# A change to a kernel

A Trainium2 kernel in raw Bass. Each change is traced through the code before it is run; then its result is given, and at the end why.

## The inputs

The reference program's inputs, by name, type and shape:

~~~text
x: float32 [100000, 48]
src: int32 [25000]
dst: int32 [25000]
edge_attr_40: float32 [25000, 40]
edge_weight: float32 [25000]
node_type_119: int32 [100000]
node_vec: float32 [100000]
L0_gnn_W1: float32 [48, 40]
L0_gnn_b1: float32 [48]
L0_gnn_W2: float32 [48, 48]
L0_gnn_b2: float32 [48]
L0_gnn_emb: float32 [119, 32]
L0_gnn_adaptW: float32 [32, 32]
L0_gnn_gamma: float32 [48]
L0_gnn_beta: float32 [48]
~~~

## The kernel

This version passes the check below. Parts that the changes do not touch are left out, as marked.

~~~python
from contextlib import ExitStack
import concourse.bass as bass
from concourse import mybir
ALU = mybir.AluOpType
ACT = mybir.ActivationFunctionType
BF16 = mybir.dt.bfloat16
F32 = mybir.dt.float32
I32 = mybir.dt.int32
AX_X = mybir.AxisListType.X
P = 128
N = 100000
H = 48
E = 25000
R_ATTR = 40
NZ = 119
G = 32
CUTOFF = 6.0
EPS = 1e-5
TOT_MIN = 1e-8
C = 4
EC = C * P
A = 2
B = C // A
NCH = -(-E // EC)
EPAD = NCH * EC
NT = NCH * C
RING = 4
PEEL = RING + 1
TG = 10
AHEAD = 13
TAIL = 4
ARING = 3
PACE = 3
BLOCKS = C * (C + 1) // 2
W = H + 2
S = H + 2
TRASH = N
LOADS = 10
PAD_ROW = N + 2 * P
SUM_J = 784
SUM_ROWS = P * SUM_J
CLEAR_J = 56
CLEARS = SUM_J // CLEAR_J
assert SUM_ROWS > PAD_ROW and SUM_J % CLEAR_J == 0
ZK = 4
ZR = ZK * P
ZW = -(-N // ZR)
NJ = N // P
REST = N - NJ * P
XJ = NJ + 1
CJ = 17
CA = 10
XP = 9
TRING = 4
NST = XJ // CJ
TPEEL = 10
assert (NST - TPEEL) % 12 == 0
ARENA = 14744
BK = 65
assert NST * CJ == XJ
XLOOP = (NCH - PEEL) * CJ
CLEAR_ROW = 700
SETUP_ROW = 680
FREE_PIECE = SETUP_ROW // CJ
SET_PHASE = 10
SET_VTS = 44
SET_TOTAL = 50
TRAIL = 9
FIRST = 13
OC = 12
OC_END = (8, 0)
GA = 9
ZRING = 3
UNROLL = 12
SPLIT = ((0, CA), (CA, CJ))
LAST = 6
def gnn_resnorm(nc, x, table, src_row, dst_col, src_col, weight, attr, z_rows, z_before, w1, b1, w2, emb_t, adapt_t,
                gamma, beta, out):
    sums = nc.dram_tensor("sums", (SUM_ROWS, S), F32, kind="Internal").ap()
    ctx = ExitStack()
    with ctx:
        def sb(name, shape, dt):
            return ctx.enter_context(nc.sbuf_tensor(name, shape, dt))
        def sem(name):
            return ctx.enter_context(nc.semaphore(name))
        def bank(name):
            return ctx.enter_context(nc.psum_tensor(name, [P, 512], F32))
        xc = sb("xc", [P, XJ, H], F32)
        late = xc[:, :, :].rearrange("p j k -> p (j k)")
        clear = late[:, CLEAR_ROW * H:CLEAR_ROW * H + CLEAR_J * S]
        assert CLEAR_ROW * H + CLEAR_J * S <= NJ * H
        def early(n, at, dt=F32, parts=P):
            a = late[0:parts, SETUP_ROW * H + at:SETUP_ROW * H + at + n]
            assert SETUP_ROW * H + at + n <= CLEAR_ROW * H
            return a if dt == F32 else a.bitcast(dt)
        srci = early(NT, 0, I32)
        embs, vts = early(NZ, NT, parts=G), early(NZ, NT + NZ, parts=G)
# ... lines 98 to 101 left out
        def carve(n, dt=F32, parts=P):
            size = n if dt != BF16 else -(-n // 2)
            at[0] += size
            assert at[0] <= ARENA
            a = arena[0:parts, at[0] - size:at[0]]
            return (a if dt == F32 else a.bitcast(dt))[:, 0:n]
        def carve3(j, k, dt=F32, parts=P):
            return carve(j * k, dt, parts).rearrange("p (j k) -> p j k", k=k)
        row = [carve(EC, I32) for _ in range(RING)]
# ... lines 111 to 153 left out
        xg_at = at[0]
        xg = carve3(XJ, 1)
        at[0] = 0
        agg_all = carve3(TRING * CJ, S)
        agg_t = [agg_all[:, q * CJ:(q + 1) * CJ, :] for q in range(TRING)]
        y_t = [carve3(CJ, H) for _ in range(TRING)]
        z_t = [carve3(CJ, H) for _ in range(TRING)]
        sq = carve3(2 * CJ, H)
        vsum = [carve3(CJ, 1) for _ in range(TRING)]
        assert at[0] <= xg_at
        gam = sb("gam", [P, 1, H], F32)
        bet = sb("bet", [P, 1, H], F32)
        bsum = sb("bsum", [P, 1, 1], F32)
        eps = sb("eps", [P, 1], F32)
        spare = sb("spare", [P, 1], F32)
        identf = sb("identf", [P, P], F32)
        mean_w = sb("mean_w", [P, P], F32)
        ones = sb("ones", [BK, P], BF16)
        bet_k = sb("bet_k", [BK, 1, H], BF16)
        ss = sb("ss", [P, 2 * CJ, 1], F32)
        sd = sb("sd", [P, 2 * CJ, 1], F32)
        rs = [sb(f"rs{n}", [P, 2 * CJ, 1], F32) for n in range(2)]
        bet_part = sb("bet_part", [P, 1, H], BF16)
        ps = [ctx.enter_context(nc.psum_tensor(f"ps{n}", [P, 2, 512], F32)) for n in range(4)]
        p_type, p_hid = ps[0][:, 0, :], ps[0][:, 1, :]
        p_gate, p_pair = ps[1][:, 0, :], ps[1][:, 1, :]
        p_agg = ps[2][:, 0, :]
        p_gx = ps[2][:, 1, 0:XP * H].rearrange("p (j k) -> p j k", k=H)
        p_xs = ps[2][:, 1, XP * H:XP * H + CJ].rearrange("p (j k) -> p j k", k=1)
        p_ms = ps[2][:, 1, XP * H + CJ:XP * H + CJ + C].rearrange("p (j k) -> p j k", k=1)
        p_gc = ps[2][:, 1, 512 - H:512].rearrange("p (j k) -> p j k", k=H)
        assert XP * H + CJ + C <= 512 - H
        p_look = [ps[3][:, n, :] for n in range(2)]
        p_z = ps
        p_gam = ps[ZRING][:, 0, 64:64 + H].rearrange("p (j k) -> p j k", j=1)
        p_rm = ps[ZRING][:, 0, 128:128 + 2 * CJ].rearrange("p (j k) -> p j k", k=1)
        p_vr = ps[ZRING][:, 1, 64:64 + 2 * CJ].rearrange("p (j k) -> p j k", k=1)
        p_vx = [ps[ZRING][:, 1, 128 + 64 * n:128 + 64 * n + 2 * CJ].rearrange("p (j k) -> p j k", k=1) for n in range(2)]
        p_rt = [ps[ZRING][:, n, 0:2 * CJ].rearrange("p (j k) -> p j k", k=1) for n in range(2)]
        s_w = sem("s_w")
        s_x = sem("s_x")
        s_xp = [sem(f"s_xp{r}") for r in range(RING)]
        s_clear = sem("s_clear")
        s_zero = sem("s_zero")
# ... lines 198 to 201 left out
        s_sc = sem("s_sc")
# ... lines 203 to 227 left out
        s_moved = sem("s_moved")
        s_idx = sem("s_idx")
        s_m1 = sem("s_m1")
        s_m2 = sem("s_m2")
        s_msg = sem("s_msg")
        s_ag = sem("s_ag")
        s_ev = sem("s_ev")
        s_xs = sem("s_xs")
        s_xd = sem("s_xd")
        s_gx = sem("s_gx")
        s_xg = sem("s_xg")
        s_gm = sem("s_gm")
        s_mv = sem("s_mv")
        s_agg = [sem(f"s_agg{q}") for q in range(TRING)]
        s_out = [sem(f"s_out{q}") for q in range(TRING)]
        s_rm, s_rt, s_t, s_y, s_q1, s_q2, s_ss, s_sd, s_rs, s_u, s_v, s_vs, s_z, s_o, s_op = (
            sem(n) for n in ("s_rm", "s_rt", "s_t", "s_y", "s_q1", "s_q2", "s_ss", "s_sd", "s_rs", "s_u", "s_v", "s_vs",
                             "s_z", "s_o", "s_op"))
        s_gam, s_vd = sem("s_gam"), sem("s_vd")
        s_vr, s_vx = sem("s_vr"), sem("s_vx")
        block = ctx.enter_context(nc.Block())
        def nth(c, first, ring, each):
            if isinstance(c, int):
                return (c // ring + 1) * each
            return (c - first % ring) * (each // ring) + each
        def row_z(q, a, b):
            n = int(a >= CA)
            return p_z[q][:, n, (a - n * CA) * H:(b - n * CA) * H].rearrange("p (j k) -> p j k", k=H)
        def outs(f):
            return OC_END[f - NST] if f >= NST - 2 else OC
        def turns(eng, body):
            for n in range(TPEEL):
                body(n, n, lambda lag, n=n: n >= lag)
            with eng.Fori(0, (NST - TPEEL) // UNROLL - 1) as i:
                for k in range(UNROLL):
                    body(i * UNROLL + (TPEEL + k), TPEEL + k, lambda lag: True)
            for n in range(NST - UNROLL, NST + LAST):
                body(n, n, lambda lag, n=n: n - lag < NST)
        @block.sync
        def _(sp):
# ... lines 268 to 270 left out
            def load(c):
                r = c % RING
                if c >= RING:
                    sp.wait_ge(s_mask, c - (RING - 1))
                    sp.wait_ge(s_ab, c - (RING - 1))
                    sp.wait_ge(s_g1, c - (RING - 1))
                sp.dma_start(row[r][:, :], src_row[c:c + 1, :].partition_broadcast(P).rearrange("p a k -> p (a k)")).then_inc(s_row[r], 16)
                sp.dma_start(att[r], attr[c:c + 1].rearrange("a r k -> (a r) k")).then_inc(s_row[r], 16)
# ... lines 279 to 283 left out
            sp.wait_ge(s_clear, 2)
            sp.wait_ge(s_w, 16 * LOADS)
            sp.wait_ge(s_src, 16)
            for n in range(2):
                sp.dma_start(sums_p[:, n * CLEAR_J * S:(n + 1) * CLEAR_J * S], clear).then_inc(s_zero, 16)
            for c in range(2, RING):
                load(c)
            for n in range(2, CLEARS):
                sp.dma_start(sums_p[:, n * CLEAR_J * S:(n + 1) * CLEAR_J * S], clear).then_inc(s_zero, 16)
            for k in range(NCH - PEEL):
                if k >= PACE:
                    sp.wait_ge(s_pool, k - PACE + 1)
                if k + RING < NCH:
                    load(k + RING)
                if k == FREE_PIECE:
                    sp.wait_ge(s_zero, 16 * CLEARS)
                    sp.wait_ge(s_set, SET_TOTAL)
                lo = k * CJ
                sp.dma_start(xc[:, lo:lo + CJ, :], x_v[:, lo:lo + CJ, :]).then_inc(s_xp[k % RING], 16)
            load(NCH - 1)
            sp.wait_ge(s_xpad, 1)
            sp.dma_start(xc[:, XLOOP:NJ, :], x_v[:, XLOOP:NJ, :]).then_inc(s_x, 16)
            sp.dma_start(xc[0:REST, NJ, :], x[NJ * P:N, :]).then_inc(s_x, 16)
            sums_v = sums[0:NJ * P, :].rearrange("(p j) c -> p j c", p=P)
            out_v = out[0:NJ * P, :].rearrange("(p j) c -> p j c", p=P)
            sp.wait_ge(s_sc, NCH * 64)
            sp.wait_ge(s_gp, NCH)
            sp.wait_ge(s_ag, NCH)
            def fetch(k, f):
                q = f % TRING
                if f >= TRING:
                    sp.wait_ge(s_t, k - (TRING - 1))
                    sp.wait_ge(s_vr, k - (TRING - 1))
                for a, b in ((0, CJ // 2), (CJ // 2, CJ)):
                    sp.dma_start(agg_t[q][:, a:b, :], sums_v[:, bass.ds(k * CJ + a, b - a), :]).then_inc(s_agg[q], 16)
            def store(k, f):
                sp.wait_ge(s_o, k + 1)
                sp.wait_ge(s_op, k + 1)
                sp.dma_start(out_v[:, bass.ds(k * CJ, CJ), :], z_t[f % TRING]).then_inc(s_out[f % TRING], 16)
            first = FIRST
            for k in range(first):
                fetch(k, k)
                if k >= TRAIL:
                    store(k - TRAIL, k - TRAIL)
            last = NST - 1
            assert (last - first) % TRING == 0
            with sp.Fori(0, (last - first) // TRING) as i:
                for k in range(TRING):
                    fetch(i * TRING + (first + k), first + k)
                    store(i * TRING + (first + k - TRAIL), first + k - TRAIL)
            q = last % TRING
            sp.wait_ge(s_t, last - (TRING - 1))
            sp.wait_ge(s_vr, last - (TRING - 1))
            sp.dma_start(agg_t[q][:, 0:CJ - 1, :], sums_v[:, last * CJ:NJ, :]).then_inc(s_agg[q], 16)
            sp.dma_start(agg_t[q][0:REST, CJ - 1, :], sums[NJ * P:N, :]).then_inc(s_agg[q], 16)
            for k in range(last - TRAIL, last):
                store(k, k)
            sp.wait_ge(s_op, NST)
            sp.dma_start(out_v[:, last * CJ:NJ, :], z_t[q][:, 0:CJ - 1, :]).then_inc(s_out[q], 16)
            sp.dma_start(out[NJ * P:N, :], z_t[q][0:REST, CJ - 1, :]).then_inc(s_out[q], 16)
            for r in range(TRING):
                sp.wait_ge(s_out[r], 16 * (1 + len(range(r, NST, TRING)) + (r == q)))
        @block.gpsimd
        def _(pool):
            nc.gpsimd.memset(ident[:, :], 0.0).then_inc(s_cst, 1)
            nc.gpsimd.memset(flip[:, :], -1.0).then_inc(s_cst, 1)
            nc.gpsimd.iota(lane[:, :], [[0, 1]], base=0, channel_multiplier=-1,
                           allow_small_or_imprecise_dtypes=True).then_inc(s_cst, 1)
            nc.gpsimd.iota(types[:, :], [[2, NZ]], base=0, channel_multiplier=0,
                           allow_small_or_imprecise_dtypes=True).then_inc(s_cst, 1)
            nc.gpsimd.iota(trash[:, :].rearrange("p (g b) -> p g b", b=2), [[0, NT // 2], [P, 2]], base=TRASH,
                           channel_multiplier=1, allow_small_or_imprecise_dtypes=True).then_inc(s_cst, 1)
            nc.gpsimd.iota(nodes[:, :], [[1, ZW]], base=0, channel_multiplier=0,
                           allow_small_or_imprecise_dtypes=True).then_inc(s_cst, 1)
            nc.gpsimd.iota(edge[:, :], [[-P * ZW, ZK]], base=0, channel_multiplier=-ZW,
                           allow_small_or_imprecise_dtypes=True).then_inc(s_cst, 1)
            pool.wait_ge(s_cst, 7)
            nc.gpsimd.affine_select(out=flip[:, :], in_=flip[:, :], compare_op=ALU.not_equal, fill=1.0,
                                    base=0, pattern=[[P, ZK]], channel_multiplier=1).then_inc(s_cst, 1)
            nc.gpsimd.affine_select(out=ident[:, :], in_=ident[:, :], compare_op=ALU.not_equal, fill=1.0,
                                    base=0, pattern=[[-1, P]], channel_multiplier=1).then_inc(s_cst, 1)
            pool.wait_ge(s_tri, 1)
            nc.gpsimd.affine_select(out=tri[:, (C - 1) * P:C * P], in_=tri[:, (C - 1) * P:C * P], compare_op=ALU.is_ge, fill=0.0,
                                    base=0, pattern=[[-1, P]], channel_multiplier=1).then_inc(s_cst, 1)
            def gather(g):
                c, t = g // C, g % C
                r = c % TG
                if g == 0:
                    pool.wait_ge(s_col, 16)
                if t == 0 and c >= TG:
                    pool.wait_ge(s_msg, c - (TG - 1))
                pool.indirect_dma_start(tg[r][:, t, :], None, table, bass.IndirectOffsetOnAxis(
                    ap=cols[:, g:g + 1], axis=0)).then_inc(s_tg[r], 16)
            def scatter(c):
                r, q = c % RING, c % ARING
                pool.wait_ge(s_ev, c + 1)
                pool.wait_ge(s_idx, c + 1)
                if c == 0:
                    pool.wait_ge(s_zero, 16 * CLEARS)
                else:
                    pool.wait_ge(s_sc, c * 16 * C)
                pool.sem_inc(s_pool, 1)
                for t in range(C):
                    pool.indirect_dma_start(sums, bass.IndirectOffsetOnAxis(ap=idx[r][:, t:t + 1], axis=0),
                                            agg[q][:, t, :], None, compute_op=ALU.add).then_inc(s_sc, 16)
            first = AHEAD * C
            for g in range(first):
                gather(g)
            spread = NCH - TAIL
            for c in range(NCH):
                scatter(c)
                if c < spread:
                    for g in range(first + (NT - first) * c // spread, first + (NT - first) * (c + 1) // spread):
                        gather(g)
            def turn_t(n, f, on):
                if on(1):
                    k, q = n - 1, (f - 1) % TRING
                    pool.wait_ge(s_t, k + 1)
                    nc.gpsimd.tensor_tensor(y_t[q], y_t[q], xc[:, bass.ds(k * CJ, CJ), :], ALU.add).then_inc(s_y, 1)
                if on(3):
                    k, q = n - 3, (f - 3) % TRING
                    pool.wait_ge(s_u, k + 1)
                    nc.gpsimd.tensor_tensor(y_t[q][:, 0:GA, :], y_t[q][:, 0:GA, :], gam[:, :, :].broadcast_to([P, GA, H]),
                                            ALU.mult).then_inc(s_v, 1)
                if on(2):
                    k, q = n - 2, (f - 2) % TRING
                    pool.wait_ge(s_rs, n - 1)
                    nc.gpsimd.tensor_tensor(y_t[q], y_t[q], rs[f % 2][:, 0:CJ, :].broadcast_to([P, CJ, H]),
                                            ALU.mult).then_inc(s_u, 1)
            turns(pool, turn_t)
        @block.scalar
        def _(act):
# ... lines 416 to 423 left out
            act.dma_start(gam[:, 0, :], gamma.partition_broadcast(P).rearrange("p a k -> p (a k)")).then_inc(s_w, 16)
            act.dma_start(bet[:, 0, :], beta.partition_broadcast(P).rearrange("p a k -> p (a k)")).then_inc(s_w, 16)
            act.wait_ge(s_set, SET_PHASE)
            nc.scalar.activation(tf[:, :], ph[:, :], ACT.Sin, scale=6.283185).then_inc(s_sin, 1)
            act.wait_ge(s_w, 16 * LOADS)
            act.wait_ge(s_set, SET_TOTAL)
            def compare(c, f, ks):
                if 0 in ks:
                    act.wait_ge(s_row[f % RING], nth(c, f, RING, 32))
                    if f >= 2:
                        act.wait_ge(s_look, 2 * (c - 1))
                for k in ks:
                    last = nc.scalar.activation(above[f % 2][:, k, :], row[f % RING], ACT.Sign, bias=edge[:, k:k + 1])
                if ZK - 1 in ks:
                    last.then_inc(s_ab, 1)
            def one_hot(c, f):
                act.wait_ge(s_bc, c + 1)
                nc.scalar.activation(apart, p_type[:, 0:EC], ACT.Abs, bias=lane).then_inc(s_apart, 1)
                act.wait_ge(s_apart, c + 1)
                if f >= 1:
                    act.wait_ge(s_aa, c)
                nc.scalar.activation(onehot, apart, ACT.Relu, scale=-1.0, bias=1.0).then_inc(s_oh, 1)
            def layer(c, f):
                act.wait_ge(s_g1, c + 1)
                if f >= 1:
                    act.wait_ge(s_g2, c)
                nc.scalar.activation(hid[0:A * H, :], p_hid[0:A * H, 0:B * P], ACT.Silu, bias=b1s).then_inc(s_si, 1)
            def gates(c, f):
                act.wait_ge(s_g2, c + 1)
                act.wait_ge(s_wb, c + 1)
                if f >= 1:
                    act.wait_ge(s_m1, c)
                for t in range(C):
                    last = nc.scalar.activation(gated[:, t, :], p_gate[:, t * H:(t + 1) * H], ACT.Identity,
                                                scale=wj_a[:, t:t + 1], bias=wb_a[:, t:t + 1])
                last.then_inc(s_gp, 1)
            def evacuate(c, f):
                act.wait_ge(s_ag, c + 1)
                if f >= ARING:
                    act.wait_ge(s_sc, (c - (ARING - 1)) * 16 * C)
                nc.scalar.activation(agg[f % ARING], p_agg[:, 0:C * S].rearrange("p (t k) -> p t k", k=S),
                                     ACT.Copy).then_inc(s_ev, 1)
            def turn(c, f, more=True):
                if more:
                    compare(c + 1, f + 1, (0, 1))
                    one_hot(c + 1, f + 1)
                    layer(c + 1, f + 1)
                    compare(c + 1, f + 1, (2,))
                gates(c, f)
                if f >= 1:
                    evacuate(c - 1, f - 1)
                if more:
                    compare(c + 1, f + 1, (3,))
# ... lines 477 to 484 left out
            def scaled(f, h, a, b):
                q = f % TRING
                for j in range(a, b):
                    last = nc.scalar.activation(z_t[q][:, j, :], row_z(f % ZRING, j, j + 1)[:, 0, :], ACT.Copy,
                                                scale=rs[h][:, CJ + j, :])
                return last
            def turn_t(n, f, on):
                if on(6):
                    act.wait_ge(s_rs, n - 2)
                    act.wait_ge(s_out[(f - 6) % TRING], nth(n - 6, f - 6, TRING, 16))
                    act.wait_ge(s_op, n - 5)
                    if f < NST + 5:
                        scaled(f - 6, (f - 1) % 2, 0, outs(f - 6)).then_inc(s_o, 1)
                if on(2) or on(5):
                    a, b = 0 if on(2) else CJ, 2 * CJ if on(5) else CJ
                    act.wait_ge(s_ss, n - 1)
                    if f >= 3:
                        act.wait_ge(s_rs, n - 2)
                    nc.scalar.activation(sd[:, a:b, :], ss[:, a:b, :], ACT.Sqrt, scale=1.0 / H, bias=eps[:, :]).then_inc(s_sd, 1)
                if on(4):
                    k, q = n - 4, (f - 4) % TRING
                    act.wait_ge(s_z, k + 1)
                    for a, b in SPLIT:
                        last = nc.scalar.activation(sq[:, CJ + a:CJ + b, :], row_z((f - 4) % ZRING, a, b), ACT.Square)
                    last.then_inc(s_q2, 1)
                if on(1):
                    k, q = n - 1, (f - 1) % TRING
                    act.wait_ge(s_y, k + 1)
                    nc.scalar.activation(sq[:, 0:CJ, :], y_t[q], ACT.Square).then_inc(s_q1, 1)
            turns(act, turn_t)
        @block.vector
        def _(dve):
            done = [0]
            def link(ins):
                done[0] += 1
                ins.then_inc(s_set, 1)
                dve.wait_ge(s_set, done[0])
            V = nc.vector
            V.memset(tri[:, :], 1.0).then_inc(s_tri, 1)
            V.memset(clear[:, 0:CLEAR_J * S // 2], 0.0).then_inc(s_clear, 1)
            V.memset(xc[:, NJ, :], 0.0).then_inc(s_xpad, 1)
            link(V.memset(eps[:, :], EPS))
            V.memset(clear[:, CLEAR_J * S // 2:CLEAR_J * S], 0.0).then_inc(s_clear, 1)
# ... lines 528 to 532 left out
            link(V.tensor_copy(tf[:, :], ti[:, :]))
            link(V.scalar_tensor_tensor(ph[:, :], ph[:, :], 0.25, tf[:, :], ALU.add, ALU.subtract))
            link(V.tensor_scalar(tf[:, :], ph[:, :], 0.5, None, ALU.is_gt))
            link(V.tensor_tensor(ph[:, :], ph[:, :], tf[:, :], ALU.subtract))
            link(V.tensor_scalar(tf[:, :], ph[:, :], -0.5, None, ALU.is_lt))
            link(V.tensor_tensor(ph[:, :], ph[:, :], tf[:, :], ALU.add))
            assert done[0] == SET_PHASE
            link(V.tensor_copy(srcf[:, :], srci[:, :]))
            dve.wait_ge(s_cst, 10)
            link(V.memset(ones[:, :], 1.0))
            link(V.tensor_copy(identf[:, :], ident[:, :]))
            link(V.tensor_scalar(mean_w[:, :], ident[:, :], -1.0 / H, None, ALU.mult))
            dve.wait_ge(s_sin, 1)
            link(V.tensor_scalar(zcol[:, :], srcf[:, :], 1.0 / ZW, None, ALU.mult))
            link(V.tensor_copy(ti[:, :], zcol[:, :]))
            link(V.tensor_copy(ph[:, :], ti[:, :]))
            link(V.scalar_tensor_tensor(zcol[:, :], ph[:, :], -float(ZW), srcf[:, :], ALU.mult, ALU.add))
            link(V.tensor_scalar(ph[:, :], zcol[:, :], 0.0, float(ZW), ALU.is_lt, ALU.mult))
            link(V.tensor_tensor(zcol[:, :], zcol[:, :], ph[:, :], ALU.add))
            link(V.tensor_scalar(ph[:, :], zcol[:, :], float(ZW), float(ZW), ALU.is_ge, ALU.mult))
            link(V.tensor_tensor(zcol[:, :], zcol[:, :], ph[:, :], ALU.subtract))
            link(V.tensor_scalar(edge[:, :], edge[:, :], 0.5, None, ALU.add))
            for k in range(ZK):
                link(V.scalar_tensor_tensor(zdiff[:, k, :], z_bef[:, k, :], flip[:, k:k + 1], z_own[:, k, :], ALU.mult, ALU.add))
            link(V.tensor_tensor(trash[:, :], trash[:, :], srcf[:, :], ALU.subtract))
            link(V.reduce_sum(bsum[:, :, :], gam[:, :, :], axis=AX_X))
            link(V.scalar_tensor_tensor(p_gc, bsum[:, :, :].broadcast_to([P, 1, H]), -1.0 / H, gam[:, :, :], ALU.mult, ALU.add))
            link(V.reduce_sum(bsum[:, :, :], bet[:, :, :], axis=AX_X))
            link(V.scalar_tensor_tensor(bet[:, :, :], bsum[:, :, :].broadcast_to([P, 1, H]), -1.0 / H, bet[:, :, :], ALU.mult, ALU.add))
            link(V.memset(bet_k[:, :, :], 0.0))
            for n in range(3):
                link(V.tensor_copy(bet_part[:, :, :], bet[:, :, :]))
                link(V.tensor_copy(bet_k[32 * n:32 * n + 1, :, :], bet_part[32 * n:32 * n + 1, :, :]))
                if n < 2:
                    link(V.tensor_tensor(bet[:, :, :], bet[:, :, :], bet_part[:, :, :], ALU.subtract))
            link(V.tensor_scalar(tf[:, :], tf[:, :], 0.5, 0.5, ALU.mult, ALU.add))
            link(V.scalar_tensor_tensor(cw[:, :], wt[:, :], CUTOFF, tf[:, :], ALU.is_lt, ALU.mult))
            dve.wait_ge(s_vt, 1)
            link(V.tensor_copy(vts[:, :], p_hid[0:G, 0:NZ]))
            s_vts = done[0]
            dve.wait_ge(s_pair0, 1)
            link(V.tensor_copy(prest[:, :], p_pair[0:NZ, 0:NZ]))
            for n in range(3):
                link(V.tensor_copy(pair[n][:, :], prest[:, :]))
                if n < 2:
                    link(V.tensor_tensor(prest[:, :], prest[:, :], pair[n][:, :], ALU.subtract))
            assert done[0] == SET_TOTAL and s_vts == SET_VTS
            def partner(c, f):
                dve.wait_ge(s_tg[f % TG], (c // TG + 1) * 64)
                if f >= 1:
                    dve.wait_ge(s_bc, c)
                V.tensor_copy(zb, tg[f % TG][:, :, H + 1].bitcast(I32)).then_inc(s_zb, 1)
            def select(c, f, g):
                dve.wait_ge(s_look, c * 2 + (g + 1))
                for b in range(2):
                    t = 2 * g + b
                    last = V.scalar_tensor_tensor(p_look[g][:, b * ZW:(b + 1) * ZW], nodes[:, :], zcol[:, bass.ds(c * C + t, 1)],
                                                  p_look[g][:, b * ZW:(b + 1) * ZW], ALU.is_equal, ALU.mult,
                                                  accum_out=z2[:, t:t + 1])
                last.then_inc(s_found, 1)
            def compare(c, f, g):
                q, r = f % 2, f % RING
                if g == 0:
                    dve.wait_ge(s_row[r], nth(c, f, RING, 32))
                    if f >= 2:
                        dve.wait_ge(s_ag, c - 1)
# ... lines 599 to 605 left out
                if g == 1:
                    last.then_inc(s_mask, 1)
            def project(lo, n, m, part, done=None):
                if part == 0:
                    dve.wait_ge(s_xd, n + 1)
                    dve.wait_ge(s_mv, done)
                    if m > n:
                        dve.wait_ge(s_xg, 2 * m)
                    V.tensor_tensor(p_gx, xc[:, bass.ds(lo, XP), :], p_gc.broadcast_to([P, XP, H]), ALU.mult).then_inc(s_gx, 1)
                elif part == 1:
                    dve.wait_ge(s_gx, 2 * m + 1)
                    V.reduce_sum(xg[:, bass.ds(lo, XP), :], p_gx, axis=AX_X).then_inc(s_xg, 1)
                elif part == 2:
                    dve.wait_ge(s_xg, 2 * m + 1)
                    V.tensor_tensor(p_gx[:, 0:CJ - XP, :], xc[:, bass.ds(lo + XP, CJ - XP), :],
                                    p_gc.broadcast_to([P, CJ - XP, H]), ALU.mult).then_inc(s_gx, 1)
                else:
                    dve.wait_ge(s_gx, 2 * m + 2)
                    V.reduce_sum(xg[:, bass.ds(lo + XP, CJ - XP), :], p_gx[:, 0:CJ - XP, :], axis=AX_X).then_inc(s_xg, 1)
            def chunk(c, f, more=True):
                r, w = f % RING, f % TG
                held = f >= PEEL
                n = c - PEEL
                if more:
                    partner(c + 1, f + 1)
                select(c, f, 0)
                if held:
                    project(n * CJ, n, n, 0, c)
                compare(c, f, 0)
# ... lines 635 to 639 left out
                dve.wait_ge(s_aa, c + 1)
                dve.wait_ge(s_found, c * 2 + 2)
                for t in range(C):
                    last = V.scalar_tensor_tensor(p_pair[:, t * NZ:(t + 1) * NZ], types[:, :], z2[:, t:t + 1],
                                                  p_pair[:, t * NZ:(t + 1) * NZ], ALU.is_equal, ALU.mult,
                                                  accum_out=adapt[:, t:t + 1])
                last.then_inc(s_ad, 1)
                if held:
                    project(n * CJ, n, n, 3)
                if f >= 1:
                    dve.wait_ge(s_gp, c)
                V.tensor_tensor(wj_a[:, :], cw[:, bass.ds(c * C, C)], tg[w][:, :, H], ALU.mult).then_inc(s_wj, 1)
                dve.wait_ge(s_wj, c + 1)
                dve.wait_ge(s_ad, c + 1)
                V.tensor_tensor(wb_a[:, :], wj_a[:, :], adapt[:, :], ALU.mult).then_inc(s_wb, 1)
                piece = f >= PEEL - 1 and more
                if piece:
                    lo = (c - (PEEL - 1)) * CJ
                    dve.wait_ge(s_xp[f % RING], (c // RING) * 16)
                    V.reduce_sum(p_xs, xc[:, bass.ds(lo, CJ), :], axis=AX_X).then_inc(s_xs, 1)
                compare(c, f, 1)
                dve.wait_ge(s_mask, c + 1)
                V.scalar_tensor_tensor(moved[:, :], cnt[:, :], 1.5, trash[:, bass.ds(c * C, C)],
                                       ALU.is_gt, ALU.mult).then_inc(s_moved, 1)
                dve.wait_ge(s_gp, c + 1)
                V.tensor_tensor(msg[:, :, :], gated[:, :, :], tg[w][:, :, 0:H], ALU.mult).then_inc(s_m1, 1)
                dve.wait_ge(s_moved, c + 1)
                if f >= RING:
                    dve.wait_ge(s_sc, (c - (RING - 1)) * 16 * C)
                V.tensor_tensor(idx[r][:, :], moved[:, :], srcf[:, bass.ds(c * C, C)], ALU.add).then_inc(s_idx, 1)
                if f >= 1:
                    dve.wait_ge(s_ag, c)
# ... lines 672 to 675 left out
                if f >= 1:
                    dve.wait_ge(s_mv, c)
                V.tensor_tensor(p_gx[:, 0:C, :], msg[:, :, :], p_gc.broadcast_to([P, C, H]), ALU.mult).then_inc(s_gm, 1)
                V.reduce_sum(p_ms, msg[:, :, :], axis=AX_X).then_inc(s_m2, 1)
                if piece:
                    dve.wait_ge(s_xs, c - (PEEL - 2))
                    V.scalar_tensor_tensor(xc[:, bass.ds(lo, CJ), :], p_xs.broadcast_to([P, CJ, H]), -1.0 / H,
                                           xc[:, bass.ds(lo, CJ), :], ALU.mult, ALU.add).then_inc(s_xd, 1)
                dve.wait_ge(s_gm, c + 1)
                V.reduce_sum(rhs[:, :, H + 1:S], p_gx[:, 0:C, :], axis=AX_X).then_inc(s_mv, 1)
                dve.wait_ge(s_m2, c + 1)
                V.scalar_tensor_tensor(rhs[:, :, 0:H], p_ms.broadcast_to([P, C, H]), -1.0 / H,
                                       msg[:, :, :], ALU.mult, ALU.add).then_inc(s_msg, 1)
            partner(0, 0)
            for c in range(NCH - 1):
                chunk(c, c)
            chunk(NCH - 1, NCH - 1, more=False)
            dve.wait_ge(s_x, 32)
            lo = XLOOP
            V.reduce_sum(xsum[:, :, :], xc[:, lo:XJ, :], axis=AX_X).then_inc(s_xs, 1)
            dve.wait_ge(s_xs, NCH - PEEL + 1)
            V.scalar_tensor_tensor(xc[:, lo:XJ, :], xsum[:, :, :].broadcast_to([P, XJ - lo, H]), -1.0 / H,
                                   xc[:, lo:XJ, :], ALU.mult, ALU.add).then_inc(s_xd, 1)
            for i in range(2):
                for part in range(4):
                    project(XLOOP + i * CJ, NCH - PEEL, NCH - PEEL + i, part, NCH)
            def turn_t(n, f, on):
                single = on(0) and f < 2
                fresh = f % 2 == 1 and on(-1)
                pair = f >= 2 and f % 2 == 0 and on(0)
                def total(k, g, a, b):
                    r = (g - g % 2) % TRING
                    for i in range(a, b):
                        dve.wait_ge(s_agg[r + i], nth(k, g, TRING, 32))
                    if g >= 1:
                        dve.wait_ge(s_rt, k)
                    V.tensor_scalar(p_rm[:, a * CJ:b * CJ, :], agg_all[:, (r + a) * CJ:(r + b) * CJ, H:H + 1], TOT_MIN, None,
                                    ALU.max).then_inc(s_rm, b - a)
                def invert(k, g, a, b):
                    h = g // 2 % 2
                    dve.wait_ge(s_rm, k + (b - a))
                    if g >= 4:
                        dve.wait_ge(s_t, k - 2)
                        dve.wait_ge(s_vr, k - 2)
                    V.reciprocal(p_rt[h][:, a * CJ:b * CJ, :], p_rm[:, a * CJ:b * CJ, :]).then_inc(s_rt, b - a)
                def column(k, g, a, b):
                    r, h = (g - g % 2) % TRING, g // 2 % 2
                    dve.wait_ge(s_rt, k + (b - a))
                    if g >= 1:
                        dve.wait_ge(s_vx, k)
                    V.tensor_tensor(p_vr[:, a * CJ:b * CJ, :], agg_all[:, (r + a) * CJ:(r + b) * CJ, H + 1:S],
                                    p_rt[h][:, a * CJ:b * CJ, :], ALU.mult).then_inc(s_vr, b - a)
                def projected(k, g, a, b):
                    h = g // 2 % 2
                    dve.wait_ge(s_vr, k + (b - a))
                    if g == 0:
                        dve.wait_ge(s_xg, 2 * (NCH - PEEL + 2))
                    if g >= 4:
                        dve.wait_ge(s_vs, k - 2)
                    V.tensor_tensor(p_vx[h][:, a * CJ:b * CJ, :], xg[:, bass.ds(k * CJ, (b - a) * CJ), :],
                                    p_vr[:, a * CJ:b * CJ, :], ALU.add).then_inc(s_vx, b - a)
                if single:
                    total(n, f, f, f + 1)
                    invert(n, f, f, f + 1)
                def sums():
                    if on(2) or on(5):
                        a, b = 0 if on(2) else CJ, 2 * CJ if on(5) else CJ
                        if on(2):
                            dve.wait_ge(s_q1, n - 1)
                        if on(5):
                            dve.wait_ge(s_q2, n - 4)
                        if f >= 3:
                            dve.wait_ge(s_sd, n - 2)
                        V.reduce_sum(ss[:, a:b, :], sq[:, a:b, :], axis=AX_X).then_inc(s_ss, 1)
                def product():
                    if on(0):
                        q, h, i = f % TRING, f // 2 % 2, f % 2
                        dve.wait_ge(s_rt, n + 1)
                        if f >= TRING:
                            dve.wait_ge(s_z, n - (TRING - 1))
                        V.tensor_tensor(y_t[q], agg_t[q][:, :, 0:H],
                                        p_rt[h][:, i * CJ:(i + 1) * CJ, :].broadcast_to([P, CJ, H]), ALU.mult).then_inc(s_t, 1)
                        if f == 1:
                            V.tensor_copy(p_gam, gam[:, :, :]).then_inc(s_gam, 1)
# ... lines 760 to 780 left out
                if on(5):
                    k, q = n - 5, (f - 5) % TRING
                    dve.wait_ge(s_rs, n - 1)
                    dve.wait_ge(s_out[q], nth(k, f - 5, TRING, 16))
                    o = outs(f - 5)
                    for a, b in SPLIT:
# ... lines 787 to 814 left out
        def _(pe):
            mm = nc.tensor.matmul
            pe.wait_ge(s_w, 16 * LOADS)
            mm(p_hid[0:G, 0:NZ], adps[:, :], embs[:, :], start=True, stop=True).then_inc(s_vt, 1)
            pe.wait_ge(s_set, SET_VTS)
            mm(p_pair[0:NZ, 0:NZ], vts[:, :], embs[:, :], start=True, stop=True).then_inc(s_pair0, 1)
            pe.wait_ge(s_set, SET_TOTAL)
            pe.wait_ge(s_cst, 10)
            def spread(c, f):
                pe.wait_ge(s_zb, c + 1)
                if f >= 1:
                    pe.wait_ge(s_apart, c)
                for t in range(C):
                    last = mm(p_type[:, t * P:(t + 1) * P], zb[:, t:t + 1].broadcast_to([P, P]), ident[:, :],
                              start=True, stop=True)
                last.then_inc(s_bc, 1)
            def layer1(c, f):
                pe.wait_ge(s_row[f % RING], nth(c, f, RING, 32))
                if f >= 1:
                    pe.wait_ge(s_si, c)
                pe.sem_inc(s_pe, 1)
                mm(p_hid[0:A * H, 0:B * P], w1s, att[f % RING], start=True, stop=True).then_inc(s_g1, 1)
            def pairs(c, f):
                pe.wait_ge(s_oh, c + 1)
                if f >= 1:
                    pe.wait_ge(s_ad, c)
                for t in range(C):
                    for n in range(3):
                        last = mm(p_pair[:, t * NZ:(t + 1) * NZ], onehot[0:NZ, t * P:(t + 1) * P], pair[n],
                                  start=(n == 0), stop=(n == 2))
                last.then_inc(s_aa, 1)
            def layer2(c, f):
                pe.wait_ge(s_si, c + 1)
                if f >= 1:
                    pe.wait_ge(s_gp, c)
                for b in range(B):
                    last = mm(p_gate[:, b * A * H:(b + 1) * A * H], hid[:, b * P:(b + 1) * P], w2s,
                              start=True, stop=True)
                last.then_inc(s_g2, 1)
            def lookup(c, f):
                pe.wait_ge(s_ab, c + 1)
                for g in range(2):
                    if f >= 1:
                        pe.wait_ge(s_found, 2 * c - (1 - g))
                    for b in range(2):
                        t = 2 * g + b
                        for k in range(ZK):
                            last = mm(p_look[g][:, b * ZW:(b + 1) * ZW], above[f % 2][:, k, t * P:(t + 1) * P],
                                      zdiff[:, k, :], start=(k == 0), stop=(k == ZK - 1))
                    last.then_inc(s_look, 1)
            def group(c, f):
                pe.wait_ge(s_msg, c + 1)
                if f >= 1:
                    pe.wait_ge(s_ev, c)
                mk = mask[f % 2]
                for k in range(C):
                    for t in range(k, C):
                        o = (t * (t + 1) // 2 + k) * P
                        last = mm(p_agg[:, k * S:(k + 1) * S], mk[:, o:o + P], rhs[:, t, :], start=(t == k), stop=(t == C - 1))
                last.then_inc(s_ag, 1)
            def turn(c, f, more=True):
                if more:
                    spread(c + 1, f + 1)
                    layer1(c + 1, f + 1)
                if f >= 1:
                    group(c - 1, f - 1)
                if more:
                    pairs(c + 1, f + 1)
                    layer2(c + 1, f + 1)
                    lookup(c + 1, f + 1)
# ... lines 885 to 888 left out
            lookup(0, 0)
            for c in range(NCH - 1):
                turn(c, c)
            turn(NCH - 1, NCH - 1, more=False)
            group(NCH - 1, NCH - 1)
            def turn_t(n, f, on):
                if not on(4):
                    return
                k, q, w = n - 4, (f - 4) % TRING, (f - 4) % ZRING
                if f - 4 >= ZRING:
                    pe.wait_ge(s_o, k - (ZRING - 1))
                    pe.wait_ge(s_op, k - (ZRING - 1))
                    pe.sem_inc(s_pe, 1)
                for a, b in SPLIT:
                    mm(row_z(w, a, b), ones[:, :], bet_k[:, :, :].broadcast_to([BK, b - a, H]), start=True, stop=False)
                    mm(row_z(w, a, b), identf[:, :], xc[:, bass.ds(k * CJ + a, b - a), :], start=False, stop=False)
                pe.wait_ge(s_vs, k + 1)
                pe.sem_inc(s_pe, 1)
                for a, b in SPLIT:
                    mm(row_z(w, a, b), mean_w[:, :], vsum[q][:, a:b, :].broadcast_to([P, b - a, H]), start=False, stop=False)
                pe.wait_ge(s_v, k + 1)
                pe.wait_ge(s_vd, k + 1)
                pe.sem_inc(s_pe, 1)
                for a, b in SPLIT:
                    last = mm(row_z(w, a, b), identf[:, :], y_t[q][:, a:b, :], start=False, stop=True)
                last.then_inc(s_z, 1)
            turns(pe, turn_t)
def kernel(x, src, dst, edge_attr_40, edge_weight, node_type_119, node_vec, L0_gnn_W1, L0_gnn_b1, L0_gnn_W2, L0_gnn_b2,
           L0_gnn_emb, L0_gnn_adaptW, L0_gnn_gamma, L0_gnn_beta):
# ... lines 918 to 920 left out
    def padded(a, fill):
        rows = np.full((EPAD - E,) + a.shape[1:], fill, a.dtype)
        return np.concatenate([np.asarray(a), rows])
# ... lines 924 to 938 left out
    arrays = {
# ... lines 940 to 950 left out
        "in_b1": np.tile(np.asarray(L0_gnn_b1), A).reshape(A * H, 1),
# ... lines 952 to 959 left out
    args = [nc.dram_tensor(k, a.shape, mybir.dt.from_np(a.dtype), kind="ExternalInput").ap() for k, a in arrays.items()]
    out = nc.dram_tensor("out", (N, H), F32, kind="ExternalOutput").ap()
# ... lines 962 to 965 left out
~~~

## The check

Each version is built for the chip and then run in the instruction-level simulator with its race detector on. The run must end, and the outputs must be finite and agree with the reference within bounds. A version can fail by a data race, a semaphore race, a deadlock, NaN or inf, wrong values, a read of memory that it has not written, or a refusal by the build. The simulator fills memory that was never written with NaN and refuses most reads of bytes that still belong to an earlier tile. The race detector takes semaphore waits and drains, with what follows from them, as order. Queue order serves between TensorE's matmuls and transposes, except in the row-tile case below; on another engine it does not order a compute instruction's write after an earlier compute instruction's read, whatever the distance. It also counts as data races, when nothing orders them, two engines on one PSUM bank and 32-partition quadrant, reads included; two matmuls from different row tiles of one tiling mode into one bank and quadrant; and two Pool instructions in which different Q7 cores both read or both write the same 16 partitions, the cores being counted from each operand's start partition. A wait on an engine's compute instruction covers its earlier compute instructions. Most reads of SBUF or PSUM bytes last written under another tensor's name are refused, padding included.

## Change 1, to the kernel above

~~~diff
--- before.py
+++ after.py
@@ -52,30 +52,34 @@
 CA = 10
 XP = 9
 TRING = 4
+QRING = 2
+KEPT = 5
+SHIFT = 7
+PIECES = NCH - PEEL + 1
 NST = XJ // CJ
 TPEEL = 10
 assert (NST - TPEEL) % 12 == 0
 ARENA = 14744
-BK = 65
 assert NST * CJ == XJ
 XLOOP = (NCH - PEEL) * CJ
 CLEAR_ROW = 700
 SETUP_ROW = 680
 FREE_PIECE = SETUP_ROW // CJ
 SET_PHASE = 10
-SET_VTS = 44
-SET_TOTAL = 50
+SET_VTS = 34
+SET_TOTAL = 40
 TRAIL = 9
 FIRST = 13
 OC = 12
 OC_END = (8, 0)
-GA = 9
+GA = 8
 ZRING = 3
 UNROLL = 12
 SPLIT = ((0, CA), (CA, CJ))
 LAST = 6
 def gnn_resnorm(nc, x, table, src_row, dst_col, src_col, weight, attr, z_rows, z_before, w1, b1, w2, emb_t, adapt_t,
                 gamma, beta, out):
+    plain = nc.dram_tensor("plain", (P * XJ, H), F32, kind="Internal").ap()
     sums = nc.dram_tensor("sums", (SUM_ROWS, S), F32, kind="Internal").ap()
     ctx = ExitStack()
     with ctx:
@@ -160,6 +164,7 @@
         z_t = [carve3(CJ, H) for _ in range(TRING)]
         sq = carve3(2 * CJ, H)
         vsum = [carve3(CJ, 1) for _ in range(TRING)]
+        x_q = [carve3(CJ, H) for _ in range(QRING)]
         assert at[0] <= xg_at
         gam = sb("gam", [P, 1, H], F32)
         bet = sb("bet", [P, 1, H], F32)
@@ -168,12 +173,9 @@
         spare = sb("spare", [P, 1], F32)
         identf = sb("identf", [P, P], F32)
         mean_w = sb("mean_w", [P, P], F32)
-        ones = sb("ones", [BK, P], BF16)
-        bet_k = sb("bet_k", [BK, 1, H], BF16)
         ss = sb("ss", [P, 2 * CJ, 1], F32)
         sd = sb("sd", [P, 2 * CJ, 1], F32)
         rs = [sb(f"rs{n}", [P, 2 * CJ, 1], F32) for n in range(2)]
-        bet_part = sb("bet_part", [P, 1, H], BF16)
         ps = [ctx.enter_context(nc.psum_tensor(f"ps{n}", [P, 2, 512], F32)) for n in range(4)]
         p_type, p_hid = ps[0][:, 0, :], ps[0][:, 1, :]
         p_gate, p_pair = ps[1][:, 0, :], ps[1][:, 1, :]
@@ -234,6 +236,9 @@
         s_ev = sem("s_ev")
         s_xs = sem("s_xs")
         s_xd = sem("s_xd")
+        s_xw = [sem(f"s_xw{r}") for r in range(RING)]
+        s_xb = sem("s_xb")
+        s_xq = [sem(f"s_xq{r}") for r in range(QRING)]
         s_gx = sem("s_gx")
         s_xg = sem("s_xg")
         s_gm = sem("s_gm")
@@ -290,6 +295,13 @@
                 load(c)
             for n in range(2, CLEARS):
                 sp.dma_start(sums_p[:, n * CLEAR_J * S:(n + 1) * CLEAR_J * S], clear).then_inc(s_zero, 16)
+            plain_v = plain.rearrange("(p j) c -> p j c", p=P)
+            def keep(p):
+                lo, hi = p * CJ, (p + 1) * CJ if p < PIECES - 1 else XJ
+                sp.wait_ge(s_xd, p + 1)
+                if p >= RING:
+                    sp.wait_ge(s_xw[p % RING], 16 * (p // RING))
+                sp.dma_start(plain_v[:, lo:hi, :], xc[:, lo:hi, :]).then_inc(s_xw[p % RING], 16)
             for k in range(NCH - PEEL):
                 if k >= PACE:
                     sp.wait_ge(s_pool, k - PACE + 1)
@@ -300,15 +312,21 @@
                     sp.wait_ge(s_set, SET_TOTAL)
                 lo = k * CJ
                 sp.dma_start(xc[:, lo:lo + CJ, :], x_v[:, lo:lo + CJ, :]).then_inc(s_xp[k % RING], 16)
+                if k >= KEPT:
+                    keep(k - KEPT)
             load(NCH - 1)
             sp.wait_ge(s_xpad, 1)
             sp.dma_start(xc[:, XLOOP:NJ, :], x_v[:, XLOOP:NJ, :]).then_inc(s_x, 16)
             sp.dma_start(xc[0:REST, NJ, :], x[NJ * P:N, :]).then_inc(s_x, 16)
+            for p in range(NCH - PEEL - KEPT, PIECES):
+                keep(p)
             sums_v = sums[0:NJ * P, :].rearrange("(p j) c -> p j c", p=P)
             out_v = out[0:NJ * P, :].rearrange("(p j) c -> p j c", p=P)
-            sp.wait_ge(s_sc, NCH * 64)
             sp.wait_ge(s_gp, NCH)
             sp.wait_ge(s_ag, NCH)
+            for r in range(RING):
+                sp.wait_ge(s_xw[r], 16 * len(range(r, PIECES, RING)))
+            sp.wait_ge(s_sc, NCH * 64)
             def fetch(k, f):
                 q = f % TRING
                 if f >= TRING:
@@ -316,6 +334,10 @@
                     sp.wait_ge(s_vr, k - (TRING - 1))
                 for a, b in ((0, CJ // 2), (CJ // 2, CJ)):
                     sp.dma_start(agg_t[q][:, a:b, :], sums_v[:, bass.ds(k * CJ + a, b - a), :]).then_inc(s_agg[q], 16)
+            def source(k, f):
+                if f >= QRING:
+                    sp.wait_ge(s_y, k - (QRING - 1))
+                sp.dma_start(x_q[f % QRING], plain_v[:, bass.ds(k * CJ, CJ), :]).then_inc(s_xq[f % QRING], 16)
             def store(k, f):
                 sp.wait_ge(s_o, k + 1)
                 sp.wait_ge(s_op, k + 1)
@@ -323,6 +345,10 @@
             first = FIRST
             for k in range(first):
                 fetch(k, k)
+                if k < QRING:
+                    source(k, k)
+                if k >= 2 * QRING:
+                    source(k - QRING, k - QRING)
                 if k >= TRAIL:
                     store(k - TRAIL, k - TRAIL)
             last = NST - 1
@@ -330,12 +356,15 @@
             with sp.Fori(0, (last - first) // TRING) as i:
                 for k in range(TRING):
                     fetch(i * TRING + (first + k), first + k)
+                    source(i * TRING + (first + k - QRING), first + k - QRING)
                     store(i * TRING + (first + k - TRAIL), first + k - TRAIL)
             q = last % TRING
             sp.wait_ge(s_t, last - (TRING - 1))
             sp.wait_ge(s_vr, last - (TRING - 1))
             sp.dma_start(agg_t[q][:, 0:CJ - 1, :], sums_v[:, last * CJ:NJ, :]).then_inc(s_agg[q], 16)
             sp.dma_start(agg_t[q][0:REST, CJ - 1, :], sums[NJ * P:N, :]).then_inc(s_agg[q], 16)
+            for k in range(last - QRING, last + 1):
+                source(k, k)
             for k in range(last - TRAIL, last):
                 store(k, k)
             sp.wait_ge(s_op, NST)
@@ -399,7 +428,8 @@
                 if on(1):
                     k, q = n - 1, (f - 1) % TRING
                     pool.wait_ge(s_t, k + 1)
-                    nc.gpsimd.tensor_tensor(y_t[q], y_t[q], xc[:, bass.ds(k * CJ, CJ), :], ALU.add).then_inc(s_y, 1)
+                    pool.wait_ge(s_xq[(f - 1) % QRING], nth(k, f - 1, QRING, 16))
+                    nc.gpsimd.tensor_tensor(y_t[q], y_t[q], x_q[(f - 1) % QRING], ALU.add).then_inc(s_y, 1)
                 if on(3):
                     k, q = n - 3, (f - 3) % TRING
                     pool.wait_ge(s_u, k + 1)
@@ -539,7 +569,6 @@
             assert done[0] == SET_PHASE
             link(V.tensor_copy(srcf[:, :], srci[:, :]))
             dve.wait_ge(s_cst, 10)
-            link(V.memset(ones[:, :], 1.0))
             link(V.tensor_copy(identf[:, :], ident[:, :]))
             link(V.tensor_scalar(mean_w[:, :], ident[:, :], -1.0 / H, None, ALU.mult))
             dve.wait_ge(s_sin, 1)
@@ -559,12 +588,6 @@
             link(V.scalar_tensor_tensor(p_gc, bsum[:, :, :].broadcast_to([P, 1, H]), -1.0 / H, gam[:, :, :], ALU.mult, ALU.add))
             link(V.reduce_sum(bsum[:, :, :], bet[:, :, :], axis=AX_X))
             link(V.scalar_tensor_tensor(bet[:, :, :], bsum[:, :, :].broadcast_to([P, 1, H]), -1.0 / H, bet[:, :, :], ALU.mult, ALU.add))
-            link(V.memset(bet_k[:, :, :], 0.0))
-            for n in range(3):
-                link(V.tensor_copy(bet_part[:, :, :], bet[:, :, :]))
-                link(V.tensor_copy(bet_k[32 * n:32 * n + 1, :, :], bet_part[32 * n:32 * n + 1, :, :]))
-                if n < 2:
-                    link(V.tensor_tensor(bet[:, :, :], bet[:, :, :], bet_part[:, :, :], ALU.subtract))
             link(V.tensor_scalar(tf[:, :], tf[:, :], 0.5, 0.5, ALU.mult, ALU.add))
             link(V.scalar_tensor_tensor(cw[:, :], wt[:, :], CUTOFF, tf[:, :], ALU.is_lt, ALU.mult))
             dve.wait_ge(s_vt, 1)
@@ -622,6 +645,11 @@
                 else:
                     dve.wait_ge(s_gx, 2 * m + 2)
                     V.reduce_sum(xg[:, bass.ds(lo + XP, CJ - XP), :], p_gx[:, 0:CJ - XP, :], axis=AX_X).then_inc(s_xg, 1)
+            def shift(p):
+                lo, hi = p * CJ, (p + 1) * CJ if p < PIECES - 1 else XJ
+                dve.wait_ge(s_xw[p % RING], 16 * (p // RING + 1))
+                dve.wait_ge(s_gx, 2 * (p + 1) if p < PIECES - 1 else 2 * (p + 2))
+                V.tensor_tensor(xc[:, lo:hi, :], xc[:, lo:hi, :], bet[:, :, :].broadcast_to([P, hi - lo, H]), ALU.add).then_inc(s_xb, 1)
             def chunk(c, f, more=True):
                 r, w = f % RING, f % TG
                 held = f >= PEEL
@@ -646,6 +674,8 @@
                 last.then_inc(s_ad, 1)
                 if held:
                     project(n * CJ, n, n, 3)
+                if f >= SHIFT:
+                    shift(c - SHIFT)
                 if f >= 1:
                     dve.wait_ge(s_gp, c)
                 V.tensor_tensor(wj_a[:, :], cw[:, bass.ds(c * C, C)], tg[w][:, :, H], ALU.mult).then_inc(s_wj, 1)
@@ -699,6 +729,8 @@
             for i in range(2):
                 for part in range(4):
                     project(XLOOP + i * CJ, NCH - PEEL, NCH - PEEL + i, part, NCH)
+            for p in range(NCH - SHIFT, PIECES):
+                shift(p)
             def turn_t(n, f, on):
                 single = on(0) and f < 2
                 fresh = f % 2 == 1 and on(-1)
@@ -899,9 +931,10 @@
                     pe.wait_ge(s_o, k - (ZRING - 1))
                     pe.wait_ge(s_op, k - (ZRING - 1))
                     pe.sem_inc(s_pe, 1)
+                if f == 4:
+                    pe.wait_ge(s_xb, PIECES)
                 for a, b in SPLIT:
-                    mm(row_z(w, a, b), ones[:, :], bet_k[:, :, :].broadcast_to([BK, b - a, H]), start=True, stop=False)
-                    mm(row_z(w, a, b), identf[:, :], xc[:, bass.ds(k * CJ + a, b - a), :], start=False, stop=False)
+                    mm(row_z(w, a, b), identf[:, :], xc[:, bass.ds(k * CJ + a, b - a), :], start=True, stop=False)
                 pe.wait_ge(s_vs, k + 1)
                 pe.sem_inc(s_pe, 1)
                 for a, b in SPLIT:
~~~

### Trace

1. The hunks in order:
 - Constants: QRING=2, KEPT=5, SHIFT=7, PIECES=45; BK goes; SET_VTS/SET_TOTAL drop by 10; GA 9→8.
 - DRAM tensor `plain`; arena views `x_q` (2 × 816 words); `ones`, `bet_k`, `bet_part` go.
 - Seven semaphores: `s_xw[4]`, `s_xb`, `s_xq[2]`.
 - SP: `keep` (xc → plain), the `s_sc` wait moved last, `source` (plain → x_q).
 - Pool: y adds `x_q` instead of `xc`.
 - DVE: ten links go; `shift` adds `bet` into `xc`.
 - PE: wait on `s_xb`; the ones/bet_k matmul goes and the xc matmul takes start=True.

2. Counts. NCH=49, XJ=782, NST=46, XLOOP=44·17=748, PIECES=45. Piece 44 covers rows 748..782, two strides. Links removed: ones 1, bet_k memset 1, loop 3+3+2=8, together 10, all before `vts`. 44→34 and 50→40 agree with the asserts. SET_PHASE counts only earlier links.

3. Space. The overlay was 3400+3264+3264+1632+68=11628 words; with x_q it is 13260. xg takes 782 and ARENA is 14744, so xg_at can be up to 13962. The carves in lines 111 to 153 are left out, so xg_at itself is not visible. No separate SBUF tensor is added and three go. The limit leaves room if ARENA is near exact.

4. Who still uses the arena bytes under x_q when `source(0)` is issued? SP has by then waited `s_gp`≥49 (ACT reads), `s_ag`≥49 (PE, and through `s_msg` the DVE chunks), all `s_xw`, and `s_sc`≥49·64 (scatter sources and indices). Could `xsum` lie there? Its last read is the last `s_xd` instruction, and keep(44) waits `s_xd`≥45. The remaining DVE work, `project` and `shift`, touches xc, bet, p_gx, p_gc and xg, and xg starts at xg_at. Closed.

5. keep. In the loop k=5 gives keep(0), and k=43 gives keep(38); afterwards 39..44. It waits `s_xd`≥p+1, produced in DVE chunk p+4 (last one in the tail). At SP trip k=p+5, load(p+9) already waited `s_mask`≥p+6, chunk p+5, so the new wait adds no deeper dependence. keep(39) follows load(48), whose mask wait is 45. keep(44) needs `s_x`≥32, and both x loads are issued before it. No cycle on SP.

6. shift. Chunk c does p=c-7: c=7 → 0, c=48 → 41; the tail does 42, 43, 44. Can DVE wait for ever? shift(0) in chunk 7 needs keep(0), at SP k=5, which needs mask 6, `s_ab` 6, `s_g1` 6 and `s_pool`≥3. Chunks 0 to 6 are done by then. `s_pool` 3 is scatter(2), preceded by gathers up to 52+144·2//45=58, so g=57, chunk 14, wanting `s_msg`≥5, already met. For shift(41) in chunk 48, keep(41) wants `s_xd`≥42 from chunk 45. It proceeds.

7. Does shift overwrite xc before readers finish? The DMA read is covered by `s_xw[p%4]`≥16(p//4+1): p=0 gives 16, p=44 gives 192, its twelfth keep. The projection reads are covered by `s_gx`≥2(p+1). Each project adds two; the last piece has m=44 and 45, total 92=2·(44+2). That wait also covers the earlier `s_xd` write and `s_xs` read on DVE, since a wait on an engine's compute instruction covers its earlier compute instructions. `bet` was linked during setup and is not modified again. Both inputs are SBUF fp32 from partition 0. Legal and ordered.

8. Can a later keep meet shift's wait? The Trainium skill's DMA page warns that two DMAs in flight on one semaphore mix partial increments. keep(p+4) first waits `s_xw`≥16(p//4+1), so keep(p) has landed in full. The final SP waits are 12, 11, 11, 11 times 16, matching len(range(r,45,4)). Clean.

9. plain. keep writes rows 0..781 on all partitions, as `(p j)` with pitch XJ; row 781 on partitions 32..127 comes from the `s_xpad` memset. source reads through the same view after all keep completions. No unwritten bytes and no layout mismatch, although x itself has pitch NJ.

10. source coverage: peeled 0, 1, then 2..10 at k=4..12; the loop has 8 trips of four, 11..42; the tail 43, 44, 45. All 46. Slot reuse: source(k) waits `s_y`≥k-1, which is the add of k-2 done. Pool waits nth(k,f-1,2,16): k=0 →16, k=20 → 176, k=21 → 176, k=45 → 368. Each count needs the full DMA for that slot, and the next DMA on it is issued only after that add. No semaphore ambiguity.

11. Could source stall SP against DVE? fetch(n), source(n-2), store(n-9): source(n-2) needs y(n-4), in Pool turn n-3, which needs DVE work up to turn n-3. Even if odd DVE turn m needs fetch(m+2) (turn_t is partly left out), SP first needs source(m-1), i.e. y(m-3), DVE turn m-2, past. At the end source(45) needs y(43), Pool turn 44: `s_t`≥44 from DVE turn 43, source(43), and the previous turn's `s_rs`≥42. DVE turn 45 wants store(36), issued after source(45), but source(45) does not need turn 45. It closes.

12. PE. `f == 4` is met once, in the peeled turn with k=0, and `s_xb`≥45 orders all later xc reads. The 45 increments come from shifts in loop and tail. SPLIT halves are separate banks (480 and 336 columns), so start=True on each xc matmul clears that bank's bits, as the Trainium skill's PSUM page requires of a group's first matmul. All 128 output partitions are named, then vsum and y accumulate. Banks in ps[2] used by p_gx are free too, because shift(44) follows the last gx and PE waits on it.

13. Values. Before, z received centred beta as bf16 parts; now xc holds centred x plus centred beta in fp32. y still adds plain x and xg still projects plain x, since shift comes after. The sum is the same function. Hidden uses of GA, p_gam or removed names (turn_t and PE setup partly left out) cannot be traced; the printed Pool half 0:8 is consistent with a split by GA.

14. Pool: y_t and x_q both start at partition 0, so cores stay on their own partitions. Its former read of shifted xc is gone, so it cannot collide with shift.

15. Weighing: nothing printed fails. The riskiest access is shift's in-place write to xc beside the keep DMA and projection; it is closed by `dve.wait_ge(s_xw[p % RING], ...)` and the `s_gx` wait. Residual risk sits in the unseen arena carves. The forecast is a pass.

Verdict before the run: it passes the check (chance of passing: 88 in 100).

### Result

The version passed the check. It also gave the right result on a Trainium2 chip.

## Why change 1 passed

A near version failed with a data race:

~~~text
PsumBankConflict: PSUM bank conflict (core 0): DVE READ(ps2) and the earlier PE WRITE(ps2) both use PSUM bank 4, partitions 0-31, and nothing orders them: the earlier instruction is PE instruction #357 and engine DVE is only synchronized with PE instructions through #342.
Prior Instruction I-9129 :  PE Matmult out=[dt.float32@ps2_set+150:[[1024, 128], [1, 50]]] in=[dt.float32@arena_set+11196:[[14744, 128], [1, 50]], dt.float32@arena_set+4480:[[14744, 128], [1, 128]]] start_tensor_calc=True stop_tensor_calc=True tile_size=(128, 128) tile_position=(0, 0)  update:S[s_ag]++1
[cut]
~~~

From that version to this one:

~~~diff
--- before.py
+++ after.py
@@ -184,5 +184,4 @@
         p_xs = ps[2][:, 1, XP * H:XP * H + CJ].rearrange("p (j k) -> p j k", k=1)
         p_ms = ps[2][:, 1, XP * H + CJ:XP * H + CJ + C].rearrange("p (j k) -> p j k", k=1)
-        p_bc = ps[2][:, 0, 512 - H:512].rearrange("p (j k) -> p j k", k=H)
         p_gc = ps[2][:, 1, 512 - H:512].rearrange("p (j k) -> p j k", k=H)
         assert XP * H + CJ + C <= 512 - H
@@ -589,5 +588,5 @@
             link(V.scalar_tensor_tensor(p_gc, bsum[:, :, :].broadcast_to([P, 1, H]), -1.0 / H, gam[:, :, :], ALU.mult, ALU.add))
             link(V.reduce_sum(bsum[:, :, :], bet[:, :, :], axis=AX_X))
-            link(V.scalar_tensor_tensor(p_bc, bsum[:, :, :].broadcast_to([P, 1, H]), -1.0 / H, bet[:, :, :], ALU.mult, ALU.add))
+            link(V.scalar_tensor_tensor(bet[:, :, :], bsum[:, :, :].broadcast_to([P, 1, H]), -1.0 / H, bet[:, :, :], ALU.mult, ALU.add))
             link(V.tensor_scalar(tf[:, :], tf[:, :], 0.5, 0.5, ALU.mult, ALU.add))
             link(V.scalar_tensor_tensor(cw[:, :], wt[:, :], CUTOFF, tf[:, :], ALU.is_lt, ALU.mult))
@@ -651,5 +650,5 @@
                 dve.wait_ge(s_xw[p % RING], 16 * (p // RING + 1))
                 dve.wait_ge(s_gx, 2 * (p + 1) if p < PIECES - 1 else 2 * (p + 2))
-                V.tensor_tensor(xc[:, lo:hi, :], xc[:, lo:hi, :], p_bc.broadcast_to([P, hi - lo, H]), ALU.add).then_inc(s_xb, 1)
+                V.tensor_tensor(xc[:, lo:hi, :], xc[:, lo:hi, :], bet[:, :, :].broadcast_to([P, hi - lo, H]), ALU.add).then_inc(s_xb, 1)
             def chunk(c, f, more=True):
                 r, w = f % RING, f % TG
~~~

The easiest place to break was `shift`. In `chunk` it runs after `project(n * CJ, n, n, 3)` and before `dve.wait_ge(s_ag, c)`, while PE may still be in `group(c-1)`, writing `p_agg = ps[2][:, 0, :]`. What keeps it right is its operand: `bet[:, :, :].broadcast_to([P, hi - lo, H])`, with `bet` centred in place in SBUF. `shift` then touches no PSUM.

The near version read `p_bc = ps[2][:, 0, 512 - H:512]` instead. Its columns (464 to 511) are disjoint from `p_agg`'s 0 to 199, but the bank is the same. The rule comes from the check, the message and the skill's PSUM page: two engines may not be on one bank and quadrant together, reads included.

The message names a PE matmul at ps2+150, updating `s_ag`: k=3 of a group. Two setup matmuls, 8·35 for chunks 0 to 7 and 60 for groups 0 to 5 give 342, counting chunk 0 like the others although part of its start is left out. Then `spread` 4, `layer1` 1 and `group(6)` 10 give 357. So the unnamed DVE read is likely the first `shift`, in chunk 7. The near version on a chip: not run.

The trace in hindsight. The forecast was right. Step 7 decided it: the `s_xw` and `s_gx` waits order the in-place write, and "Both inputs are SBUF fp32 from partition 0" removes the bank conflict, though it does not name `p_agg` or `group` as the neighbour. Steps 3, 9, 11 and 13 rested partly on left-out lines: the arena carves, the definition of `x_v`, and parts of `turn_t`. The pass settles the build doubt of step 3 and, in the simulator, the value and deadlock doubts of 11 and 13; the chip run separately gave the right result.

To carry over. When a change adds a VectorE read inside a loop where TensorE writes PSUM, check which bank and quadrant each operand lies in, not only its columns. A constant kept in an accumulation bank needs an order against every matmul there that writes a quadrant it lies in, while one in SBUF does not.
